# Gated delta-rule attention layer with a table-quantised feed-forward part

A Trainium2 kernel in Tile, and a series of changes to it. Each change is traced through the code, then its result is given.

The kernel normalises the input into `xnT`, then works through 32 supers (8 head groups by 4), each of 8 tiles of two 64-row chunks. `channel` projects with matmuls into two-bank `pp` tiles and applies a four-tap convolution and Silu. `norms`, `scores`, `invert`, `build` and `expand` prepare the triangular factors, `step` reads and updates the running state, and `project_out` applies the gate. Except for `expand`, a plain function, these are Python generators interleaved by the strings in `SLOTS`, `invert` by `next` and the others through `go` and `resume`, with the heap `due` holding those that yielded a wait. Tile orders the accesses and gives slots by tag, while `lut_pieces` fills `wgu_d` and `wd_d` for the feed-forward part.

## The inputs

The reference program's inputs, by name, type and shape:

~~~text
L0_attn_x: float32 [4, 1024, 256]
L0_attn_W_qkv: float32 [8192, 256]
L0_attn_W_z: float32 [4096, 256]
L0_attn_W_b: float32 [32, 256]
L0_attn_W_a: float32 [32, 256]
L0_attn_W_out: float32 [256, 4096]
L0_attn_conv_w: float32 [8192, 4]
L0_attn_dt_bias: float32 [32]
L0_attn_A_log: float32 [32]
L0_attn_norm_w: float32 [128]
L0_ffn_lut: float32 [16]
L0_ffn_gate_idx: int32 [688, 256]
L0_ffn_up_idx: int32 [688, 256]
L0_ffn_down_idx: int32 [256, 688]
~~~

## The kernel

This version passes the check below. Parts that the changes do not touch are left out, as marked.

~~~python
from contextlib import ExitStack
from heapq import heapify, heappop, heappush
from itertools import chain
import concourse.bass as bass
import concourse.tile as tile
from concourse import mybir
from concourse._compat import with_exitstack
F32 = mybir.dt.float32
I32 = mybir.dt.int32
AF = mybir.ActivationFunctionType
ALU = mybir.AluOpType
P = 128
B, S, HID = 4, 1024, 256
NK, NV, D = 16, 32, 128
KCONV = 4
H = KCONV - 1
KEY, VAL = NK * D, NV * D
NT = B * S
NTILE = NT // P
KC = HID // P
HG = 4
NG = NV // HG
MG = HG // 2
C = 64
NPAIR = B // 2
NCH = S // C
BT = 2 * C
SB = 8
NSB = NTILE // SB
BS = 32
INTER, NLUT = 688, 16
LN_EPS, RMS_EPS, NRM2_MIN = 1e-5, 1e-6, 1e-24
LOG1P_SERIES = 1 / 64
BIG = 1e30
PIECE = 344
END = object()
OUT_LAG = 5
COMPUTE = {
# ... lines 39 to 43 left out
I_TILES = [(i, min(P, INTER - i)) for i in range(0, INTER, P)]
def bc(ap, shape):
    return ap.to_broadcast(shape)
@with_exitstack
# ... lines 48 to 64 left out
):
    nc = tc.nc
    V, A, G_, T_ = nc.vector, nc.scalar, nc.gpsimd, nc.tensor
    const = ctx.enter_context(tc.tile_pool(name="const", bufs=1))
    big = ctx.enter_context(tc.tile_pool(name="big", bufs=1))
    dram = ctx.enter_context(tc.tile_pool(name="dram", bufs=1, space=bass.MemoryType.DRAM))
    psum = ctx.enter_context(tc.tile_pool(name="psum", bufs=4, space=bass.MemoryType.PSUM))
    psum2 = ctx.enter_context(tc.tile_pool(name="psum2", bufs=2, space=bass.MemoryType.PSUM))
    def bank(name):
        return psum.tile([P, 512], F32, tag="ps", name=name)
    def two_banks(name):
        return psum2.tile([P, 2, 512], F32, tag="pp", name=name)
    def filled(name, val, cols=P):
        t = const.tile([P, cols], F32, name=name)
        G_.memset(t, val)
        return t
    def select(t, base, mult, pattern, op=ALU.is_ge):
        G_.affine_select(
            out=t, in_=t, compare_op=op, fill=0.0, base=base, pattern=pattern, channel_multiplier=mult
        )
# ... lines 85 to 93 left out
    triuc = const.tile([P, C], F32, name="triuc")
# ... lines 95 to 98 left out
    above = const.tile([P, C], F32, name="above")
    G_.tensor_scalar(above, triuc, -1.0, BIG, ALU.add, ALU.mult)
    cw = const.tile([P, (2 * KEY + VAL) // P, KCONV], F32, name="cw")
    nc.sync.dma_start(cw, convw)
    nw = const.tile([P, 1], F32, name="nw")
    nc.sync.dma_start(nw, normw)
    lutb = const.tile([P, NLUT], F32, name="lutb")
    nc.sync.dma_start(lutb, lut.to_broadcast([P, NLUT]))
    xnT = big.tile([P, KC, B, H + S], F32, name="xnT")
    G_.memset(xnT[:, :, :, 0:H], 0.0)
    def by_rows(ps, rhs, ti):
        n, p = divmod(ti, NPAIR)
        for kc in range(KC):
            for ab in range(2):
                T_.matmul(
                    ps[ab * C : (ab + 1) * C, :],
                    lhsT=xnT[:, kc, 2 * p + ab, H + n * C : H + (n + 1) * C],
                    rhs=rhs(kc),
                    start=kc == 0,
                    stop=kc == KC - 1,
                )
    wgu_d = dram.tile([2, HID, INTER], F32, name="wgu_d")
    wd_d = dram.tile([INTER, HID], F32, name="wd_d")
    acc_d = dram.tile([NTILE, P, HID], F32, name="acc_d")
    DK = 6 * NTILE * HG
    dk_d = dram.tile([NG, P, DK], F32, name="dk_d")
    rows_d = dram.tile([NG, 2, NTILE * HG, C], F32, name="rows_d")
    def rows_of(t, n0, n, p, ab):
        r = (2 * p + ab) * S + n0 * C
        return t[r : r + n * C, :].rearrange("(n t) d -> t n d", t=C)
    def tile_rows(xt, p, ab):
        return xt.rearrange("q (n p) d -> q n p d", p=NPAIR)[ab * C : (ab + 1) * C, :, p, :]
    def layer_norm_stats(pool, src, n, tag):
        mv = pool.tile([P, n, 2], F32, tag=f"mv{tag}", name=f"mv{tag}")
        for i in range(n):
            st = pool.tile([P, 6], F32, tag=f"st{tag}", name=f"st{tag}")
            V.bn_stats(st, src(i))
            V.bn_aggr(mv[:, i, :], st)
        r = pool.tile([P, n], F32, tag=f"r{tag}", name=f"r{tag}")
        G_.tensor_scalar_add(r, mv[:, :, 1], LN_EPS)
        G_.tensor_tensor(r, r, bc(rsqrt, [P, n]), ALU.pow)
        return mv, r
    def normed_to(dst, src, mv, r, i):
        V.tensor_scalar(dst, src, mv[:, i, 0:1], r[:, i : i + 1], ALU.subtract, ALU.mult)
    def transposed(dst, srcs):
        for kc in range(KC):
            pt = bank("pt")
            for i, src in enumerate(srcs):
                T_.transpose(pt[:, i * P : (i + 1) * P], src[:, kc * P : (kc + 1) * P], ident)
            to = dst(kc)
            A.copy(to, pt if len(to.shape) == 2 else pt.rearrange("p (n b t) -> p n b t", n=2, b=B))
    with tc.tile_pool(name="pre", bufs=2) as pre, tc.tile_pool(name="gates", bufs=1) as gp:
        wb = gp.tile([P, KC, 2 * NV], F32, name="wb")
        nc.sync.dma_start(wb, wba.rearrange("(c p) n -> p c n", p=P))
        dtr = gp.tile([P, NV], F32, name="dtr")
        nc.sync.dma_start(dtr, dtb.to_broadcast([P, NV]))
        nea = gp.tile([P, NV], F32, name="nea")
        nc.sync.dma_start(nea, alog.to_broadcast([P, NV]))
        ba = gp.tile([P, 2 * NG, NTILE, HG], F32, name="ba")
        sel = []
        for ab in range(2):
            rows = gp.tile([P, P], F32, name=f"sel{ab}")
# ... lines 161 to 163 left out
        for s in range(NSB):
            xt = pre.tile([P, SB, HID], F32, name="xt")
# ... lines 166 to 184 left out
        GW = NTILE * HG
# ... lines 186 to 188 left out
        beta, y, u, w, d, l = (gp.tile([P, NG * GW], F32, name=f"gate{i}") for i in range(6))
        def heads(t):
            return bc(t.rearrange("p (g h) -> p g h", h=HG).unsqueeze(2), full)
        def by_group(t):
            return t.rearrange("p (g t h) -> p g t h", g=NG, h=HG)
# ... lines 194 to 212 left out
        dk = gp.tile([P, NG, DK], F32, name="dk")
        V.tensor_copy(dk[:, :, 3 * GW : 4 * GW], beta.rearrange("p (g x) -> p g x", g=NG))
        for gs in range(0, NG, 4):
# ... lines 216 to 234 left out
            rows = pre.tile([P, 4, P], F32, tag="rows", name="rows")
# ... lines 236 to 240 left out
    def lut_pieces(pool):
# ... lines 242 to 249 left out
        for src, dst, n, cols in jobs:
            ix = pool.tile([P, PIECE], I32, tag="lx", name="lx")
            w = pool.tile([P, PIECE], F32, tag="lw", name="lw")
            nc.sync.dma_start(ix[:n, :cols], src)
            for e in range(NLUT):
                t = pool.tile([P, PIECE], F32, tag="lt", name="lt") if e else None
# ... lines 256 to 263 left out
    with ExitStack() as main:
        w1 = main.enter_context(tc.tile_pool(name="w1", bufs=1))
        w2 = main.enter_context(tc.tile_pool(name="w2", bufs=2))
        sc = main.enter_context(tc.tile_pool(name="sc", bufs=1))
        sd = main.enter_context(tc.tile_pool(name="sd", bufs=5, space=bass.MemoryType.DRAM))
        pieces = lut_pieces(sc)
        def t4(name, bufs=1):
            return sc.tile([P, HG, P], F32, tag=name, name=name, bufs=bufs)
        h4 = [P, HG, P]
        def as4(ps):
            return ps.rearrange("p (h i) -> p h i", h=HG)
        NZ = 3
        zeroed = {}
        for name in ("ue", "ae"):
            zeroed[name] = [w1.tile(h4, F32, tag=f"{name}{i}", name=name) for i in range(NZ)]
            for t in zeroed[name]:
                G_.memset(t, 0.0)
        NQ = SB * HG * 2 // 4
        pads = [w1.tile([P, NQ, P], F32, tag=f"pad{i}", name="pad") for i in range(2)]
        for t in pads:
            G_.memset(t, 0.0)
        states = [w1.tile([P, 2, HG, P], F32, tag=f"S{p}", name="S") for p in range(NPAIR)]
        wsrc = wqkv.rearrange("(c p) (n i) -> p c n i", p=P, i=P)
        w_qk, w_v, w_z, w_o, dks = {}, {}, {}, {}, {}
        def load_qk(g):
            wq = w1.tile([P, KC, 2 * MG, P], F32, tag="wq", name="wq")
            for j, at in enumerate((MG * g, NK + MG * g)):
                for kc in range(KC):
                    nc.sync.dma_start(wq[:, kc, MG * j : MG * (j + 1), :], wsrc[:, kc, at : at + MG, :])
            w_qk[g] = wq
            dk = w2.tile([P, DK], F32, tag="dkm", name="dkm")
            nc.sync.dma_start(dk, dk_d[g])
            nth = NTILE * HG
            views = [dk[:, i * nth : (i + 1) * nth].rearrange("p (t h) -> p t h", h=HG) for i in range(4)]
            views.append(dk[:, 4 * nth :].rearrange("p (t a h) -> p t a h", a=2, h=HG))
            dks[g] = views
        def load_v(g):
            wv = w1.tile([P, KC, HG, P], F32, tag="wv", name="wv")
            at = 2 * NK + HG * g
            for kc in range(KC):
                nc.sync.dma_start(wv[:, kc, :, :], wsrc[:, kc, at : at + HG, :])
            w_v[g] = wv
        def load_z(g):
            rows = slice(g * HG * P, (g + 1) * HG * P)
            wzs = w1.tile([P, KC, HG * P], F32, tag="wzs", name="wzs")
            nc.sync.dma_start(wzs, wz[:, rows].rearrange("(c p) n -> p c n", p=P))
            w_z[g] = wzs
        def load_o(g):
            rows = slice(g * HG * P, (g + 1) * HG * P)
            wo = w1.tile([P, HG, HID], F32, tag="wo", name="wo")
            nc.sync.dma_start(wo, wout[rows, :].rearrange("(h p) n -> p h n", p=P))
            G_.tensor_scalar_mul(wo, wo, nw)
            w_o[g] = wo
        class Super:
            def __init__(self, n):
                self.g, self.s = divmod(n, NSB)
                self.t0 = self.s * SB
                self.first = self.s == 0
                self.last = self.s == NSB - 1
                self.qk, self.qku, self.vt, self.cores, self.rr, self.exp = {}, {}, {}, {}, {}, {}
        supers = [Super(n) for n in range(NG * NSB)]
        def channel(k, blk, n, far):
            last = k.last and blk == 1
            if n < 2 * MG:
                m, j = divmod(n, 2)
                if n == 0:
                    k.qk[blk] = [
                        w1.tile([P, 2, NPAIR, 2, 2, C], F32, tag=f"qk{i}", name=f"qk{i}", bufs=2)
                        for i in range(MG)
                    ]
                    if blk == 0:
                        k.qkd = sd.tile([SB, P, MG, 2, 2 * C], F32, tag="qkd", name="qkd")
                    if k.g not in w_qk:
                        load_qk(k.g)
                wt = w_qk[k.g][:, :, MG * j + m, :]
                ch = (NK if j else 0) + MG * k.g + m
                dst = k.qk[blk][m][:, :, :, 1 - j, :, :]
            else:
                h = n - 2 * MG
                if h == 0:
                    k.vt[blk] = [
                        w1.tile([P, 512], F32, tag="vt", name="vt", bufs=2 * HG) for _ in range(HG)
                    ]
                    if k.g not in w_v:
                        load_v(k.g)
                wt = w_v[k.g][:, :, h, :]
                ch = 2 * NK + HG * k.g + h
                dst = k.vt[blk][h].rearrange("p (n q a t) -> p n q a t", n=2, q=NPAIR, a=2)
            ps = two_banks("pp").rearrange("p q (a t) -> p (q a) t", a=2)
            c0 = (k.t0 // NPAIR + 2 * blk) * C
            for p in range(NPAIR):
                for kc in range(KC):
                    T_.matmul(
                        ps[:, 2 * p : 2 * p + 2, : H + BT],
                        lhsT=wt[:, kc, :],
                        rhs=xnT[:, kc, 2 * p : 2 * p + 2, c0 : c0 + H + BT],
                        start=kc == 0,
                        stop=kc == KC - 1,
                    )
            if last and k.g + 1 < NG:
                if n == 2 * MG - 1:
                    load_qk(k.g + 1)
                if n == 2 * MG + HG - 1:
                    load_v(k.g + 1)
            cv = sc.tile([P, B, BT], F32, tag="cv", name="cv", bufs=3)
            A.activation(cv, ps[:, :, H : H + BT], AF.Copy, scale=cw[:, ch, H : H + 1])
            yield far
            for i in reversed(range(H)):
                V.scalar_tensor_tensor(cv, ps[:, :, i : i + BT], cw[:, ch, i : i + 1], cv, ALU.mult, ALU.add)
                if i == H - 1:
                    yield 1
            yield 2
            A.activation(dst, cv.rearrange("p (q a) (n t) -> p n q a t", a=2, n=2), AF.Silu)
            if n < 2 * MG:
                nc.sync.dma_start(
                    k.qkd[4 * blk : 4 * blk + 4, :, m, 1 - j, :].rearrange("u p t -> p u t"),
                    dst.rearrange("p n q a t -> p (n q) (a t)"),
                )
        def norms(k, blk):
            if blk == 0:
                k.n2 = w2.tile([P, SB, MG, 2], F32, tag="n2", name="n2", bufs=5)
                k.cc = w2.tile([P, SB, HG], F32, tag="cc", name="cc", bufs=5)
                k.cd = w2.tile([P, SB, HG], F32, tag="cd", name="cd", bufs=5)
                k.ms = w2.tile([P, SB, HG], F32, tag="ms", name="ms", bufs=5)
                k.ltd = sd.tile([P, SB, HG, C], F32, tag="ltd", name="ltd")
                k.atd = sd.tile([P, SB, HG, C], F32, tag="atd", name="atd")
                k.vd, k.vtd = (sd.tile([P, BS, BS], F32, tag=f"vd{i}", name="vd") for i in range(2))
                k.nd = sd.tile([P, NQ, BS], F32, tag="nd", name="nd")
            us = slice(4 * blk, 4 * blk + 4)
            squares = []
            for m in range(MG):
                for j in range(2):
                    src = k.qk[blk][m][:, :, :, j, :, :].rearrange("p n q a t -> p (n q) (a t)")
                    sq = sc.tile([P, 4, P], F32, tag="sq", name="sq", bufs=4)
                    A.activation(sq, src, AF.Square)
                    squares.append(sq)
                yield
            ps = bank("pn")
            for q, sq in enumerate(squares):
                T_.matmul(
                    ps[q * BS : (q + 1) * BS, :],
                    lhsT=ones,
                    rhs=sq.rearrange("p i t -> p (i t)"),
                    start=True,
                    stop=True,
                )
            nT = sc.tile([P, 4, P], F32, tag="sq", name="nT", bufs=4)
            A.copy(nT, as4(ps))
            yield
            ps = bank("pn")
            for i in range(4):
                T_.transpose(as4(ps)[:, i, :], nT[:, i, :], ident)
            n2 = k.n2[:, us]
            V.tensor_scalar_max(
                n2.rearrange("p u m j -> p u (m j)"),
# ... lines 419 to 421 left out
            rk = w2.tile([P, 4, MG], F32, tag="rk", name="rk")
            V.reciprocal(rk, n2[:, :, :, 0])
            t0 = k.t0 + 4 * blk
            V.tensor_tensor(
                k.cc[:, us].rearrange("p u (m h) -> p u m h", h=2),
                dks[k.g][3][:, t0 : t0 + 4, :].rearrange("p u (m h) -> p u m h", h=2),
                bc(rk.unsqueeze(3), [P, 4, MG, 2]),
                ALU.mult,
            )
            V.scalar_tensor_tensor(
                k.cd[:, us], k.cc[:, us], 1.0, dks[k.g][1][:, t0 : t0 + 4, :], ALU.mult, ALU.mult
            )
        def roots(k):
            k.nnk = w2.tile([P, SB, MG], F32, tag="nnk", name="nnk", bufs=5)
            A.activation(k.nnk, k.n2[:, :, :, 0], AF.Sqrt)
            A.mul(k.nnk, k.nnk, -1.0)
            yield
        def scores(k, blk):
            us = [4 * blk + 2 * n for n in range(2)]
            sh = [P, 2, HG, C]
            dcs = []
            for u0 in us:
                th = (k.t0 + u0) * HG
                dc = sc.tile(sh, F32, tag="dc", name="dc", bufs=2)
                for ab in range(2):
                    src = rows_d[k.g, ab, th : th + 2 * HG, :].rearrange("r i -> (r i)").unsqueeze(0)
                    nc.sync.dma_start(
                        dc[ab * C : (ab + 1) * C].rearrange("p u h i -> p (u h i)"), src.to_broadcast([C, 2 * HG * C])
                    )
                dcs.append(dc)
            yield
            for u0, dc in zip(us, dcs):
                gcol = dks[k.g][2][:, k.t0 + u0 : k.t0 + u0 + 2, :].unsqueeze(3)
                G_.tensor_tensor(dc, dc, bc(gcol, sh), ALU.subtract)
                G_.tensor_tensor(dc, dc, bc(above.unsqueeze(1).unsqueeze(1), sh), ALU.add)
            yield
            for dc in dcs:
                A.activation(dc, dc, AF.Exp)
            yield 1
            for u0, dc in zip(us, dcs):
                G_.tensor_tensor(dc, dc, bc(k.cc[:, u0 : u0 + 2, :].unsqueeze(3), sh), ALU.mult)
            for n, (u0, dc) in enumerate(zip(us, dcs)):
                yield
                kkq = bank("kkq")
                kq5 = kkq.rearrange("p (u m j i) -> p u m j i", u=2, m=MG, j=2)
                for p in range(2):
                    for m in range(MG):
                        src = k.qk[blk][m][:, n, p]
                        for ab in range(2):
                            T_.matmul(
                                kq5[ab * C : (ab + 1) * C, p, m, :, :],
                                lhsT=src[:, 0, ab, :],
# ... lines 474 to 478 left out
                for name, j, dst in (("lT", 0, k.ltd), ("aT", 1, k.atd)):
                    o = sc.tile(sh, F32, tag=name, name=name)
# ... lines 481 to 487 left out
        def invert(k):
            lb = sc.tile([P, BS, BS], F32, tag="lb", name="lb")
# ... lines 490 to 493 left out
            v = sc.tile([P, BS, BS], F32, tag="v", name="v")
# ... lines 495 to 497 left out
            for j in range(BS - 1):
                w = BS - 1 - j
                sh = [P, j + 1, w]
                t = sc.tile([P, BS * BS // 4], F32, tag="rank1", name="rank1", bufs=2)
# ... lines 502 to 508 left out
        def build(k):
            pad1, pad2 = pads
            mt = sc.tile([P, NQ, BS], F32, tag="mt", name="mt")
# ... lines 512 to 528 left out
            for w in range(NQ):
                y, z = divmod(w, 4)
                T_.matmul(
                    ps[z * BS : (z + 1) * BS, y * P : (y + 1) * P],
                    lhsT=mt[:, w, :],
                    rhs=pad1[:, w, :],
                    start=True,
                    stop=True,
                )
            m1 = sc.tile([P, NQ, BS], F32, tag="m1", name="m1")
            A.copy(m1.rearrange("p (q y) j -> p y q j", q=4), ps.rearrange("p (y q j) -> p y q j", y=4, q=4))
            yield
            ps = bank("m2")
            for i in range(NQ):
                y, q = divmod(i, 4)
                g = 4 * q + y
                T_.matmul(
                    ps[q * BS : (q + 1) * BS, y * P : (y + 1) * P],
                    lhsT=m1[:, g, :],
                    rhs=pad2[:, g, :],
                    start=True,
                    stop=True,
                )
            nb = sc.tile([P, NQ, BS], F32, tag="mt", name="nb")
            A.activation(nb, ps.rearrange("p (w i) -> p w i", i=BS), AF.Copy, scale=-1.0)
            nc.sync.dma_start(k.nd, nb)
        def expand(k, u):
            at = (supers.index(k) * SB + u) % NZ
            ue, ae = (zeroed[name][at] for name in ("ue", "ae"))
            for q in range(4):
                rows = slice(q * BS, (q + 1) * BS)
                src = k.vd[q * BS + u * HG : q * BS + (u + 1) * HG, :, :]
                nc.sync.dma_start(ue[rows, :, rows], src.rearrange("h c i -> c h i"))
            for ab in range(2):
                a0 = ab * C
                lo, hi = slice(a0, a0 + BS), slice(a0 + BS, a0 + C)
                hb, w = divmod(u * HG, NQ)
                q = slice((2 * ab + hb) * BS, (2 * ab + hb + 1) * BS)
                nc.sync.dma_start(ue[lo, :, hi], k.nd[q, w : w + HG, :])
                half = slice(a0, a0 + C)
                nc.sync.dma_start(ae[half, :, half], k.atd[half, u, :, :])
            k.exp[u] = ue, ae
            qku = sc.tile([P, MG, 2, 2, C], F32, tag="qku", name="qku", bufs=2)
            nc.sync.dma_start(qku.rearrange("p m j a t -> p m j (a t)"), k.qkd[u])
            k.qku[u] = qku
        def step(k, u):
            blk, un = divmod(u, 4)
            n, p = divmod(un, 2)
            ti = k.t0 + u
            ex, _, _, _, el = dks[k.g]
            first = k.first and u < 2
            last = k.last and u >= SB - 2
            S_ = states[p]
            qk, vt = k.qku.pop(u), k.vt[blk]
            pv = bank("pv")
            for h in range(HG):
                T_.transpose(as4(pv)[:, h, :], vt[h][:, un * P : (un + 1) * P], ident)
            x0 = t4("x0")
            for m in range(MG):
                two = slice(2 * m, 2 * m + 2)
                A.activation(x0[:, two, :], as4(pv)[:, two, :], AF.Copy, scale=k.nnk[:, u, m : m + 1])
            yield
            if not first:
                got = []
                for j in range(2):
                    ps = bank("pkqs")
                    for m in range(MG):
                        two = slice(2 * m, 2 * m + 2)
                        for ab in range(2):
                            T_.matmul(
                                as4(ps)[ab * C : (ab + 1) * C, two, :],
                                lhsT=qk[:, m, j, ab, :],
                                rhs=S_[:, ab, two, :],
                                start=True,
                                stop=True,
                            )
                    got.append(ps)
                qs = t4("qs")
                for h in range(HG):
                    e = ex[:, ti, h : h + 1]
                    V.scalar_tensor_tensor(x0[:, h, :], as4(got[0])[:, h, :], e, x0[:, h, :], ALU.mult, ALU.add)
                    A.activation(qs[:, h, :], as4(got[1])[:, h, :], AF.Copy, scale=e)
            yield
            ue, ae = k.exp.pop(u)
            def applied(w, src, name):
                ps = bank(name)
                for h in range(HG):
                    T_.matmul(as4(ps)[:, h, :], lhsT=w[:, h, :], rhs=src[:, h, :], start=True, stop=True)
                return ps
            px = applied(ue, x0, "px")
            xs = t4("xs")
            A.activation(xs, as4(px), AF.Copy, scale=-1.0)
            if not last:
                pk = bank("pk")
                for m in range(MG):
                    T_.transpose(as4(pk)[:, m, :], qk[:, m, 0].rearrange("p a t -> p (a t)"), ident)
                kt = t4("kt")
                for h in range(HG):
                    A.activation(kt[:, h, :], as4(pk)[:, h // 2, :], AF.Copy, scale=k.cd[:, u, h : h + 1])
                if not first:
                    flat = S_.rearrange("p a h d -> p (a h) d")
                    decay = el[:, ti].rearrange("p a h -> p (a h)").unsqueeze(2)
                    G_.tensor_tensor(flat, flat, bc(decay, [P, 2 * HG, P]), ALU.mult)
            yield
            po = applied(ae, xs, "po")
            core = t4("core", OUT_LAG)
            if first:
                V.tensor_copy(core, as4(po))
            else:
                V.tensor_tensor(core, as4(po), qs, ALU.add)
            k.cores[u] = core
            yield
            junk = sc.tile([P, P], F32, tag="junk", name="junk")
            for h in range(HG):
                A.activation(junk, core[:, h, :], AF.Square, accum_out=k.ms[:, u, h : h + 1])
            yield
            if not last:
                pu = two_banks("pu")
                for h in range(HG):
                    for ab in range(2):
                        half = slice(ab * C, (ab + 1) * C)
                        T_.matmul(
                            as4(pu[:, ab])[:, h, :], lhsT=kt[half, h, :], rhs=xs[half, h, :], start=True, stop=True
                        )
                yield 2
                state = S_.rearrange("p a h d -> p (a h d)")
                if first:
                    V.tensor_copy(state, pu.rearrange("p a n -> p (a n)"))
                else:
                    V.tensor_tensor(state, pu.rearrange("p a n -> p (a n)"), state, ALU.add)
        def rms(k, blk):
            us = slice(4 * blk, 4 * blk + 4)
            rr = w2.tile([P, 4, HG], F32, tag="rr", name="rr", bufs=3)
            eq = w2.tile([P, 4, MG], F32, tag="eq", name="eq")
            V.tensor_scalar_mul(eq, k.n2[:, us, :, 1], RMS_EPS * D)
            V.scalar_tensor_tensor(
                rr.rearrange("p c (m h) -> p (c m) h", h=2),
                k.ms[:, us, :].rearrange("p c (m h) -> p (c m) h", h=2),
                1.0 / D,
                bc(eq.rearrange("p c m -> p (c m)").unsqueeze(2), [P, 4 * MG, 2]),
                ALU.mult,
                ALU.add,
            )
            V.reciprocal(rr, rr)
# ... lines 673 to 676 left out
        def project_out(k, u):
            end = k.last and u == SB - 1 and k.g + 1 < NG
            wzs = w_z[k.g]
            ti = k.t0 + u
            ac = sc.tile([P, HID], F32, tag="ac", name="ac", bufs=3)
            if k.g:
                nc.sync.dma_start(ac, acc_d[ti])
            pz = bank("pz")
            by_rows(pz, lambda kc: wzs[:, kc, :], ti)
            if end:
                load_z(k.g + 1)
            zs = t4("zs")
            A.activation(zs, as4(pz), AF.Silu)
            yield 1
            G_.tensor_tensor(zs, zs, bc(k.rr[u // 4][:, u % 4, :].unsqueeze(2), h4), ALU.mult)
# ... lines 692 to 710 left out
            if end:
                load_o(k.g + 1)
        def drain(*gens):
            for gen in gens:
                for _ in gen:
                    pass
        place, due, count = 0, [], 0
        def resume(gen):
            nonlocal count
            wait = next(gen, None)
            if wait:
                heappush(due, (place + wait, count, gen))
                count += 1
        def go(gen):
            nonlocal place
            late = [entry for entry in due if entry[2] is gen]
            while late:
                due.remove(late[0])
                heapify(due)
                resume(gen)
                late = [entry for entry in due if entry[2] is gen]
            if gen is not None:
                resume(gen)
            place += 1
            while due and due[0][0] <= place:
                resume(heappop(due)[2])
        load_qk(0)
        load_v(0)
        load_z(0)
        load_o(0)
        older, gated, started = None, None, {}
        def work(kind, n, *args):
            if not 0 <= n < len(supers):
                return None
            key = (kind, n, *args)
            if key not in started:
                started[key] = kind(supers[n], *args)
            return started[key]
        LQ = 2 * SB + 5
        LV = SB // 2
        SLOTS = [
            "A v1 O3 s N0 v1 T n J O4 N1 Z v2 B n N2 v1 U n s",
            "A v1 O3 N0 v1 T J O4 N1 r Z v2 B N2 q s v1 U",
            "A v1 O3 N0 v1 T J O4 N1 Z s v1 B N2 n v1 U",
            "b A O3 N0 T J O4 N1 Z s B N2 U b",
            "v1 A b O3 s N0 v1 T n J O4 N1 Z v2 B n N2 v1 U n s",
            "A v1 O3 N0 v1 T J O4 N1 r Z v2 B N2 q s v1 U",
            "A v1 O3 N0 v1 T J O4 N1 Z s v1 B N2 n v1 U",
            "A v1 O3 N0 v1 T J O4 N1 Z s v1 B N2 v1 U",
        ]
        NU = NTILE // 4
        row2 = [P, 2, HID]
        def raw(tag, bufs, shape=h4):
            return w1_or_sc[tag].tile(shape, F32, tag=tag, name=tag, bufs=bufs)
        w1_or_sc = {t: sc for t in ("sq", "dc", "lT", "aT", "cv", "x0", "core")}
        w1_or_sc.update({t: w1 for t in ("qk0", "qk1", "vt")})
        ffn = {}
        def begin_ffn():
# ... lines 769 to 781 left out
        def weights_ffn():
            ffn["wgu"] = [
                t.rearrange("p w i -> p (w i)")[:, : KC * INTER].rearrange("p (c i) -> p c i", c=KC) for t in pads
            ]
            for n in range(2):
                nc.sync.dma_start(ffn["wgu"][n], wgu_d[n].rearrange("(c p) i -> p c i", p=P))
        def last_ffn():
            flat = lambda t: t.rearrange("p " + " ".join("abcde"[: len(t.shape) - 1]) + " -> p (" + " ".join("abcde"[: len(t.shape) - 1]) + ")")
            hs = [raw("vt", 2 * HG, [P, 512]) for _ in range(2 * HG)] + [flat(raw("cv", 3, [P, B, BT])) for _ in range(3)]
            ffn["h"] = hs + [flat(raw("x0", 1))]
            ffn["y"] = [flat(raw("core", OUT_LAG)).rearrange("p (i d) -> p i d", d=HID) for _ in range(4)]
        def rows2(name, v, ring):
            pair = [ffn[name][(2 * v + i) % (2 * ring)] for i in range(2)]
            return pair, [pair[i // 2][:, i % 2, :] for i in range(4)]
        def chunk_rows(t, n, ab):
            return t.rearrange("(p b t) d -> b t p d", p=NPAIR, b=2)[ab, n * C : (n + 1) * C]
        def fetch(v):
            xt, _ = rows2("x", v, 4)
            acb, _ = rows2("a", v, 2)
            for i in range(2):
                for ab in range(2):
                    nc.sync.dma_start(xt[i][ab * C : (ab + 1) * C], chunk_rows(x, 2 * v + i, ab))
                at = 4 * v + 2 * i
                nc.sync.dma_start(acb[i], acc_d[at : at + 2].rearrange("t p d -> p t d"))
# ... lines 806 to 845 left out
        def down(v, i):
            _, y = rows2("y", v, 2)
            py = bank("py")
            for n, (_, k) in enumerate(I_TILES):
                T_.matmul(
                    py[:, :HID],
                    lhsT=ffn["h"][v % 2 * len(I_TILES) + n][:k, i * P : (i + 1) * P],
                    rhs=ffn["wd"][n // 4][:k, n % 4, :],
                    start=n == 0,
                    stop=n == len(I_TILES) - 1,
                )
            A.copy(y[i], py[:, :HID])
        def ended(v, tiles):
            _, y = rows2("y", v, 2)
            xp, xt = rows2("x", v, 4)
            mv, r = layer_norm_stats(w2, lambda i: y[tiles[i]], len(tiles), f"d{len(tiles)}")
            yield
            for n, i in enumerate(tiles):
                normed_to(y[i], y[i], mv, r, n)
                G_.tensor_add(xt[i], xt[i], y[i])
                if i % 2:
                    for ab in range(2):
                        nc.sync.dma_start(chunk_rows(out, 2 * v + i // 2, ab), xp[i // 2][ab * C : (ab + 1) * C])
            yield
        def early_ffn():
            begin_ffn()
            gens = [prepared(v) for v in range(2)]
            for gen in gens:
                next(gen)
            yield
            for gen in gens:
                while next(gen, END) is not END:
                    yield
            gens = [prepared(v) for v in range(2, 4)]
            weights_ffn()
            for gen in gens:
                next(gen)
            yield
            for two in range(5):
                for gen in gens:
                    next(gen, None)
                yield
        EARLY = len(supers) * SB - 16
        early = early_ffn()
        units = [(k, u) for k in supers for u in range(SB)]
        with tc.manual_schedule(engines=COMPUTE):
            for s in range(-LQ, len(units)):
                n, i = divmod(s, SB)
                nq, iq = divmod(s + LQ, SB)
                nv, iv = divmod(s + LV, SB)
                gens = {}
                newer = step(*units[s]) if s >= 0 else None
                for c in "01234":
                    gens["N" + c], gens["O" + c] = newer, older
                gens["J"] = older
                gens["T"] = gens["U"] = gated
                gated = project_out(*units[s - OUT_LAG]) if s >= OUT_LAG else None
                gens["Z"] = gated
                if 0 <= nv < len(supers):
                    gens["A"] = channel(supers[nv], iv // 4, 2 * MG + iv % 4, 2)
                if nq < len(supers):
                    gens["B"] = channel(supers[nq], iq // 4, iq % 4, 1)
                inv = work(invert, nq - 1 if iq >= 4 else nq - 2)
                made = work(build, nq - 2)
                root = [work(rms, *divmod(s // 4 - 1, 2))] + ([work(roots, n + 1)] if i == 4 else [])
                ahead = units[s + 1] if 0 <= s + 1 < len(units) else None
                if ahead and ahead[1]:
                    expand(*ahead)
                for name in SLOTS[iq].split():
                    c = name[0]
                    if c == "v":
                        for _ in range(int(name[1:]) if inv else 0):
                            next(inv, None)
                        continue
                    block = 2 * nq + iq // 4 - (iq % 4 != 2 or c == "s")
                    if c in "rq":
                        for gen in filter(None, root[: 1 if c == "r" else 2]):
                            resume(gen)
                        continue
                    if c == "n":
                        gen = work(norms, *divmod(block, 2))
                    elif c == "s":
                        gen = work(scores, *divmod(block, 2))
                    elif c == "b":
                        gen = made
                    else:
                        gen = gens.get(name)
                    go(gen)
                    if name == "O4":
                        next(pieces, None)
                        if ahead and not ahead[1]:
                            expand(*ahead)
                if inv and iq == 2:
                    drain(inv)
                older = newer
                if s >= EARLY:
                    next(early, None)
            drain(older)
            drain(rms(supers[-1], 1))
            drain(*(gen for _, _, gen in sorted(due)))
            drain(early)
# ... lines 947 to 949 left out
            while rest or part:
                for gen in rest[:2]:
                    if next(gen, END) is END:
                        rest.remove(gen)
                if part and next(part, END) is END:
                    part = None
            for v in range(NU):
                nxt = gate_up(v + 1) if v + 1 < NU else None
                side = [ended(v - 1, range(4))] if v else []
                if 4 <= v + 2 < NU:
                    side.append(prepared(v + 2))
                    next(side[-1])
                side = chain(*side)
                if nxt:
                    next(nxt)
                for i in range(4):
                    down(v, i)
                    next(side, None)
                    if not nxt:
                        drain(ended(v, [i]))
                while nxt and next(nxt, END) is not END:
                    next(side, None)
                drain(side)
def kernel(
# ... lines 974 to 987 left out
):
# ... lines 989 to 1009 left out
    for name, v in ins.items():
        v = np.ascontiguousarray(v)
        arrays[f"in_{name}"] = v
        args.append(
            nc.dram_tensor(f"in_{name}", v.shape, mybir.dt.from_np(v.dtype), kind="ExternalInput").ap()
        )
    args.append(nc.dram_tensor("out_y", (NT, HID), F32, kind="ExternalOutput").ap())
# ... lines 1017 to 1021 left out
~~~

## The check

Each version is built for the chip and then run in the instruction-level simulator with its race detector on. The run must end, and the outputs must be finite and agree with the reference within bounds. A version can fail by a data race (a PSUM bank conflict among them), a semaphore race, a deadlock, NaN or inf, wrong values, a read of memory that it has not written, or a refusal by the build. The simulator fills memory that was never written with NaN and refuses most reads of bytes that still belong to an earlier tile. Tile gives a tile its slot at its first write; tiles of one tag take their slots in the order in which the code first writes them, while other ready work may be reordered; a deadlock over slots is found when the kernel is built.

## Change 1, to the kernel above

~~~diff
--- before.py
+++ after.py
@@ -383,7 +383,7 @@
             if blk == 0:
                 k.n2 = w2.tile([P, SB, MG, 2], F32, tag="n2", name="n2", bufs=5)
                 k.cc = w2.tile([P, SB, HG], F32, tag="cc", name="cc", bufs=5)
-                k.cd = w2.tile([P, SB, HG], F32, tag="cd", name="cd", bufs=5)
+                k.ncd = w2.tile([P, SB, HG], F32, tag="ncd", name="ncd", bufs=5)
                 k.ms = w2.tile([P, SB, HG], F32, tag="ms", name="ms", bufs=5)
                 k.ltd = sd.tile([P, SB, HG, C], F32, tag="ltd", name="ltd")
                 k.atd = sd.tile([P, SB, HG, C], F32, tag="atd", name="atd")
@@ -429,7 +429,7 @@
                 ALU.mult,
             )
             V.scalar_tensor_tensor(
-                k.cd[:, us], k.cc[:, us], 1.0, dks[k.g][1][:, t0 : t0 + 4, :], ALU.mult, ALU.mult
+                k.ncd[:, us], k.cc[:, us], -1.0, dks[k.g][1][:, t0 : t0 + 4, :], ALU.mult, ALU.mult
             )
         def roots(k):
             k.nnk = w2.tile([P, SB, MG], F32, tag="nnk", name="nnk", bufs=5)
@@ -619,12 +619,13 @@
             xs = t4("xs")
             A.activation(xs, as4(px), AF.Copy, scale=-1.0)
             if not last:
+                yg = t4("yg")
+                V.tensor_tensor(yg, as4(px), bc(k.ncd[:, u, :].unsqueeze(2), h4), ALU.mult)
                 pk = bank("pk")
                 for m in range(MG):
                     T_.transpose(as4(pk)[:, m, :], qk[:, m, 0].rearrange("p a t -> p (a t)"), ident)
-                kt = t4("kt")
-                for h in range(HG):
-                    A.activation(kt[:, h, :], as4(pk)[:, h // 2, :], AF.Copy, scale=k.cd[:, u, h : h + 1])
+                kt = sc.tile([P, MG, P], F32, tag="kt", name="kt")
+                A.copy(kt, as4(pk)[:, :MG, :])
                 if not first:
                     flat = S_.rearrange("p a h d -> p (a h) d")
                     decay = el[:, ti].rearrange("p a h -> p (a h)").unsqueeze(2)
@@ -644,11 +645,12 @@
             yield
             if not last:
                 pu = two_banks("pu")
-                for h in range(HG):
+                for m in range(MG):
+                    two = slice(2 * m, 2 * m + 2)
                     for ab in range(2):
                         half = slice(ab * C, (ab + 1) * C)
                         T_.matmul(
-                            as4(pu[:, ab])[:, h, :], lhsT=kt[half, h, :], rhs=xs[half, h, :], start=True, stop=True
+                            as4(pu[:, ab])[:, two, :], lhsT=kt[half, m, :], rhs=yg[half, two, :], start=True, stop=True
                         )
                 yield 2
                 state = S_.rearrange("p a h d -> p (a h d)")
@@ -749,14 +751,14 @@
         LQ = 2 * SB + 5
         LV = SB // 2
         SLOTS = [
-            "A v1 O3 s N0 v1 T n J O4 N1 Z v2 B n N2 v1 U n s",
-            "A v1 O3 N0 v1 T J O4 N1 r Z v2 B N2 q s v1 U",
-            "A v1 O3 N0 v1 T J O4 N1 Z s v1 B N2 n v1 U",
+            "A v1 O3 s v1 N0 v1 T n J O4 N1 v2 Z B n N2 U n s",
+            "A O3 N0 T J O4 N1 v2 r Z B N2 q s U",
+            "A v1 O3 v1 N0 v2 T J O4 N1 v2 Z s B N2 n U",
             "b A O3 N0 T J O4 N1 Z s B N2 U b",
-            "v1 A b O3 s N0 v1 T n J O4 N1 Z v2 B n N2 v1 U n s",
-            "A v1 O3 N0 v1 T J O4 N1 r Z v2 B N2 q s v1 U",
-            "A v1 O3 N0 v1 T J O4 N1 Z s v1 B N2 n v1 U",
-            "A v1 O3 N0 v1 T J O4 N1 Z s v1 B N2 v1 U",
+            "v1 A b O3 s v1 N0 v1 T n J O4 N1 v2 Z B n N2 U n s",
+            "A O3 N0 T J O4 N1 v2 r Z B N2 q s U",
+            "A v1 O3 v1 N0 v1 T J O4 N1 v2 Z s B N2 n U",
+            "A v1 O3 v1 N0 v2 T J O4 N1 v2 Z s B N2 U",
         ]
         NU = NTILE // 4
         row2 = [P, 2, HID]
@@ -904,7 +906,7 @@
                 if 0 <= nv < len(supers):
                     gens["A"] = channel(supers[nv], iv // 4, 2 * MG + iv % 4, 2)
                 if nq < len(supers):
-                    gens["B"] = channel(supers[nq], iq // 4, iq % 4, 1)
+                    gens["B"] = channel(supers[nq], iq // 4, iq % 4, 0 if s < -LV and iq % 2 else 1)
                 inv = work(invert, nq - 1 if iq >= 4 else nq - 2)
                 made = work(build, nq - 2)
                 root = [work(rms, *divmod(s // 4 - 1, 2))] + ([work(roots, n + 1)] if i == 4 else [])
@@ -932,7 +934,8 @@
                         gen = gens.get(name)
                     go(gen)
                     if name == "O4":
-                        next(pieces, None)
+                        if s >= 0:
+                            next(pieces, None)
                         if ahead and not ahead[1]:
                             expand(*ahead)
                 if inv and iq == 2:
~~~

The change moves the key decay from `kt` into a new `yg`, pairs heads in the state matmuls, reorders `SLOTS`, starts `pieces` at `s >= 0`, and passes `far` 0 to some early `channel` calls. Two things are to be checked: whether `-1.0` in `ncd` gives `yg` the sign and scale `pu` needs, and whether `resume` runs every `channel` generator to its end.

`k.ncd` is `cc` times -1.0 times the `dks[k.g][1]` factor, so `yg` is `px` times minus the old `k.cd`. The old product was `kt` scaled by `cd` against `xs`, which is minus `px`. The factor belongs to one row and head and moves from one operand's row to the other's, and heads `2 * m` and `2 * m + 1` share one key block. Sign and scale of `pu` hold.

`resume` runs `wait = next(gen, None)` and pushes the generator only under `if wait:`. The first yield of `channel` is `yield far`. At `s` = -20, `nq` is 0 and `iq` is 1, so `far` is 0, which is false: the generator is not pushed. `gens` is rebuilt at each step, so nothing resumes it, and its taps, its Silu and its store are never traced.

That call has `n` = 1, so `j` = 1 and `dst` is index 0 of `qk0`; the call with `n` = 0 wrote index 1 only. At `s` = -19 the slot `n` has `block` 0 and starts `norms(supers[0], 0)`. Its first `A.activation(sq, src, AF.Square)` reads index 0 of `qk0`, bytes left from pools such as `gates` that closed before `w1` opened.

Verdict: it reads memory that it has not written, or goes out of bounds.

Result: the version read memory that it had not written, or went out of bounds.

~~~text
RuntimeError: Attempt to read data for sbuf tensor qk0_658 (id: 91) accessed memory that's potentially conflicting with
  - gate5_524 (line 189, id: 72)
  - dk_544 (line 213, id: 73)
~~~

## Change 2, to the kernel above

This one passes the check and is taken as given; a later change starts from it.

~~~diff
--- before.py
+++ after.py
@@ -367,11 +367,17 @@
                     load_v(k.g + 1)
             cv = sc.tile([P, B, BT], F32, tag="cv", name="cv", bufs=3)
             A.activation(cv, ps[:, :, H : H + BT], AF.Copy, scale=cw[:, ch, H : H + 1])
-            yield far
-            for i in reversed(range(H)):
-                V.scalar_tensor_tensor(cv, ps[:, :, i : i + BT], cw[:, ch, i : i + 1], cv, ALU.mult, ALU.add)
-                if i == H - 1:
-                    yield 1
+            if far:
+                yield far
+                for i in reversed(range(H)):
+                    V.scalar_tensor_tensor(cv, ps[:, :, i : i + BT], cw[:, ch, i : i + 1], cv, ALU.mult, ALU.add)
+                    if i == H - 1:
+                        yield 1
+            else:
+                for i in reversed(range(H)):
+                    t = w1.tile([P, 512], F32, tag="vt", name="tap", bufs=2 * HG).rearrange("p (b t) -> p b t", b=B)
+                    A.activation(t, ps[:, :, i : i + BT], AF.Copy, scale=cw[:, ch, i : i + 1])
+                    G_.tensor_add(cv, cv, t)
             yield 2
             A.activation(dst, cv.rearrange("p (q a) (n t) -> p n q a t", a=2, n=2), AF.Silu)
             if n < 2 * MG:
@@ -383,7 +389,7 @@
             if blk == 0:
                 k.n2 = w2.tile([P, SB, MG, 2], F32, tag="n2", name="n2", bufs=5)
                 k.cc = w2.tile([P, SB, HG], F32, tag="cc", name="cc", bufs=5)
-                k.cd = w2.tile([P, SB, HG], F32, tag="cd", name="cd", bufs=5)
+                k.ncd = w2.tile([P, SB, HG], F32, tag="ncd", name="ncd", bufs=5)
                 k.ms = w2.tile([P, SB, HG], F32, tag="ms", name="ms", bufs=5)
                 k.ltd = sd.tile([P, SB, HG, C], F32, tag="ltd", name="ltd")
                 k.atd = sd.tile([P, SB, HG, C], F32, tag="atd", name="atd")
@@ -429,7 +435,7 @@
                 ALU.mult,
             )
             V.scalar_tensor_tensor(
-                k.cd[:, us], k.cc[:, us], 1.0, dks[k.g][1][:, t0 : t0 + 4, :], ALU.mult, ALU.mult
+                k.ncd[:, us], k.cc[:, us], -1.0, dks[k.g][1][:, t0 : t0 + 4, :], ALU.mult, ALU.mult
             )
         def roots(k):
             k.nnk = w2.tile([P, SB, MG], F32, tag="nnk", name="nnk", bufs=5)
@@ -619,12 +625,13 @@
             xs = t4("xs")
             A.activation(xs, as4(px), AF.Copy, scale=-1.0)
             if not last:
+                yg = t4("yg")
+                V.tensor_tensor(yg, as4(px), bc(k.ncd[:, u, :].unsqueeze(2), h4), ALU.mult)
                 pk = bank("pk")
                 for m in range(MG):
                     T_.transpose(as4(pk)[:, m, :], qk[:, m, 0].rearrange("p a t -> p (a t)"), ident)
-                kt = t4("kt")
-                for h in range(HG):
-                    A.activation(kt[:, h, :], as4(pk)[:, h // 2, :], AF.Copy, scale=k.cd[:, u, h : h + 1])
+                kt = sc.tile([P, MG, P], F32, tag="kt", name="kt")
+                A.copy(kt, as4(pk)[:, :MG, :])
                 if not first:
                     flat = S_.rearrange("p a h d -> p (a h) d")
                     decay = el[:, ti].rearrange("p a h -> p (a h)").unsqueeze(2)
@@ -644,11 +651,12 @@
             yield
             if not last:
                 pu = two_banks("pu")
-                for h in range(HG):
+                for m in range(MG):
+                    two = slice(2 * m, 2 * m + 2)
                     for ab in range(2):
                         half = slice(ab * C, (ab + 1) * C)
                         T_.matmul(
-                            as4(pu[:, ab])[:, h, :], lhsT=kt[half, h, :], rhs=xs[half, h, :], start=True, stop=True
+                            as4(pu[:, ab])[:, two, :], lhsT=kt[half, m, :], rhs=yg[half, two, :], start=True, stop=True
                         )
                 yield 2
                 state = S_.rearrange("p a h d -> p (a h d)")
@@ -749,14 +757,14 @@
         LQ = 2 * SB + 5
         LV = SB // 2
         SLOTS = [
-            "A v1 O3 s N0 v1 T n J O4 N1 Z v2 B n N2 v1 U n s",
-            "A v1 O3 N0 v1 T J O4 N1 r Z v2 B N2 q s v1 U",
-            "A v1 O3 N0 v1 T J O4 N1 Z s v1 B N2 n v1 U",
+            "A v1 O3 s v1 N0 v1 T n J O4 N1 v2 Z B n N2 U n s",
+            "A O3 N0 T J O4 N1 v2 r Z B N2 q s U",
+            "A v1 O3 v1 N0 v2 T J O4 N1 v2 Z s B N2 n U",
             "b A O3 N0 T J O4 N1 Z s B N2 U b",
-            "v1 A b O3 s N0 v1 T n J O4 N1 Z v2 B n N2 v1 U n s",
-            "A v1 O3 N0 v1 T J O4 N1 r Z v2 B N2 q s v1 U",
-            "A v1 O3 N0 v1 T J O4 N1 Z s v1 B N2 n v1 U",
-            "A v1 O3 N0 v1 T J O4 N1 Z s v1 B N2 v1 U",
+            "v1 A b O3 s v1 N0 v1 T n J O4 N1 v2 Z B n N2 U n s",
+            "A O3 N0 T J O4 N1 v2 r Z B N2 q s U",
+            "A v1 O3 v1 N0 v1 T J O4 N1 v2 Z s B N2 n U",
+            "A v1 O3 v1 N0 v2 T J O4 N1 v2 Z s B N2 U",
         ]
         NU = NTILE // 4
         row2 = [P, 2, HID]
@@ -904,7 +912,7 @@
                 if 0 <= nv < len(supers):
                     gens["A"] = channel(supers[nv], iv // 4, 2 * MG + iv % 4, 2)
                 if nq < len(supers):
-                    gens["B"] = channel(supers[nq], iq // 4, iq % 4, 1)
+                    gens["B"] = channel(supers[nq], iq // 4, iq % 4, 0 if s < -LV and iq % 2 else 1)
                 inv = work(invert, nq - 1 if iq >= 4 else nq - 2)
                 made = work(build, nq - 2)
                 root = [work(rms, *divmod(s // 4 - 1, 2))] + ([work(roots, n + 1)] if i == 4 else [])
@@ -932,7 +940,8 @@
                         gen = gens.get(name)
                     go(gen)
                     if name == "O4":
-                        next(pieces, None)
+                        if s >= 0:
+                            next(pieces, None)
                         if ahead and not ahead[1]:
                             expand(*ahead)
                 if inv and iq == 2:
~~~

## Change 3, on top of change 2

~~~diff
--- before.py
+++ after.py
@@ -755,6 +755,7 @@
                 started[key] = kind(supers[n], *args)
             return started[key]
         LQ = 2 * SB + 5
+        PIECES = 1, 0, 1, 4, 1, 0, 1, 0
         LV = SB // 2
         SLOTS = [
             "A v1 O3 s v1 N0 v1 T n J O4 N1 v2 Z B n N2 U n s",
@@ -940,8 +941,7 @@
                         gen = gens.get(name)
                     go(gen)
                     if name == "O4":
-                        if s >= 0:
-                            next(pieces, None)
+                        next(pieces, None)
                         if ahead and not ahead[1]:
                             expand(*ahead)
                 if inv and iq == 2:
~~~

The change defines `PIECES` without using it and removes the `s >= 0` condition, so `pieces` is resumed once at every `O4`, from `s = -LQ` on. Two things are to be checked: whether the `lut_pieces` work fits among the early `channel` taps without a slot deadlock, and whether one resumption per step completes `wgu_d` and `wd_d` before they are read.

From `s` = -21 to -5 the odd `iq` steps start eight `channel` calls with `far` 0, so 24 `tap` tiles pass through the 8 slots of `vt`. Each is written on `A` and read once, by the `G_.tensor_add(cv, cv, t)` traced right after it; for its slot a tap waits only for the add of the tap eight before. `k.vt` follows from `s` = -4. `lut_pieces` takes `lx`, `lw` and `lt` from `sc`, tags that no other printed line uses, and one generator fixes their order wherever its resumptions fall. The two share no slot, and each slot wait points to an instruction traced earlier, so no circle closes.

`O4` stands once in each of the eight strings of `SLOTS`. `EARLY` is 256 - 16 = 240, so `next(early, None)`, which leads to `begin_ffn` and `weights_ffn`, first runs at the end of step 240. By then `pieces` has been resumed 262 times, against 241 in the version it starts from, and at each step from 0 the lead is 21. Every table write is traced no later than there, and the readers have not moved. `PIECES` is never read.

Verdict: it passes the check.

Result: the version passed the check.

## Change 4, to the kernel above

~~~diff
--- before.py
+++ after.py
@@ -384,6 +384,7 @@
                 k.n2 = w2.tile([P, SB, MG, 2], F32, tag="n2", name="n2", bufs=5)
                 k.cc = w2.tile([P, SB, HG], F32, tag="cc", name="cc", bufs=5)
                 k.cd = w2.tile([P, SB, HG], F32, tag="cd", name="cd", bufs=5)
+                k.cs = w2.tile([P, SB, HG // 2], F32, tag="cs", name="cs", bufs=5)
                 k.ms = w2.tile([P, SB, HG], F32, tag="ms", name="ms", bufs=5)
                 k.ltd = sd.tile([P, SB, HG, C], F32, tag="ltd", name="ltd")
                 k.atd = sd.tile([P, SB, HG, C], F32, tag="atd", name="atd")
@@ -431,6 +432,10 @@
             V.scalar_tensor_tensor(
                 k.cd[:, us], k.cc[:, us], 1.0, dks[k.g][1][:, t0 : t0 + 4, :], ALU.mult, ALU.mult
             )
+            for ab in range(2):
+                nc.sync.dma_start(
+                    k.cs[(1 - ab) * C : (2 - ab) * C, us, :], k.cd[ab * C : (ab + 1) * C, us, HG // 2 :]
+                )
         def roots(k):
             k.nnk = w2.tile([P, SB, MG], F32, tag="nnk", name="nnk", bufs=5)
             A.activation(k.nnk, k.n2[:, :, :, 0], AF.Sqrt)
@@ -566,7 +571,9 @@
                 q = slice((2 * ab + hb) * BS, (2 * ab + hb + 1) * BS)
                 nc.sync.dma_start(ue[lo, :, hi], k.nd[q, w : w + HG, :])
                 half = slice(a0, a0 + C)
-                nc.sync.dma_start(ae[half, :, half], k.atd[half, u, :, :])
+                oth = slice(C - a0, P - a0)
+                nc.sync.dma_start(ae[half, : HG // 2, half], k.atd[half, u, : HG // 2, :])
+                nc.sync.dma_start(ae[oth, HG // 2 :, half], k.atd[half, u, HG // 2 :, :])
             k.exp[u] = ue, ae
             qku = sc.tile([P, MG, 2, 2, C], F32, tag="qku", name="qku", bufs=2)
             nc.sync.dma_start(qku.rearrange("p m j a t -> p m j (a t)"), k.qkd[u])
@@ -610,32 +617,53 @@
                     A.activation(qs[:, h, :], as4(got[1])[:, h, :], AF.Copy, scale=e)
             yield
             ue, ae = k.exp.pop(u)
-            def applied(w, src, name):
-                ps = bank(name)
-                for h in range(HG):
-                    T_.matmul(as4(ps)[:, h, :], lhsT=w[:, h, :], rhs=src[:, h, :], start=True, stop=True)
-                return ps
-            px = applied(ue, x0, "px")
+            def applied(w, src, name, across):
+                pair = [bank(name) for _ in range(2)]
+                for i in range(HG // 2):
+                    for n in range(2):
+                        h = n * HG // 2 + i
+                        for ab in range(2):
+                            at = ab * C
+                            to = C - at if n else at
+                            row, col = (at, to) if across else (to, at)
+                            T_.matmul(
+                                as4(pair[n])[col : col + C, i, :],
+                                lhsT=w[row : row + C, h, at : at + C],
+                                rhs=src[row : row + C, h, :],
+                                start=True,
+                                stop=True,
+                            )
+                return pair
+            px = applied(ue, x0, "px", True)
             xs = t4("xs")
-            A.activation(xs, as4(px), AF.Copy, scale=-1.0)
+            for n in range(2):
+                two = slice(n * HG // 2, (n + 1) * HG // 2)
+                A.activation(xs[:, two, :], as4(px[n])[:, : HG // 2, :], AF.Copy, scale=-1.0)
             if not last:
-                pk = bank("pk")
-                for m in range(MG):
-                    T_.transpose(as4(pk)[:, m, :], qk[:, m, 0].rearrange("p a t -> p (a t)"), ident)
+                pk = as4(px[0])[:, HG // 2 :, :]
+                T_.transpose(pk[:, 0, :], qk[:, 0, 0].rearrange("p a t -> p (a t)"), ident)
+                for ab in range(2):
+                    T_.matmul(
+                        pk[(1 - ab) * C : (2 - ab) * C, 1, :], lhsT=qk[:, 1, 0, ab, :], rhs=ident, start=True, stop=True
+                    )
                 kt = t4("kt")
                 for h in range(HG):
-                    A.activation(kt[:, h, :], as4(pk)[:, h // 2, :], AF.Copy, scale=k.cd[:, u, h : h + 1])
+                    n, i = divmod(h, HG // 2)
+                    c = k.cs[:, u, i : i + 1] if n else k.cd[:, u, i : i + 1]
+                    A.activation(kt[:, h, :], pk[:, n, :], AF.Copy, scale=c)
                 if not first:
                     flat = S_.rearrange("p a h d -> p (a h) d")
                     decay = el[:, ti].rearrange("p a h -> p (a h)").unsqueeze(2)
                     G_.tensor_tensor(flat, flat, bc(decay, [P, 2 * HG, P]), ALU.mult)
             yield
-            po = applied(ae, xs, "po")
+            po = applied(ae, xs, "po", False)
             core = t4("core", OUT_LAG)
-            if first:
-                V.tensor_copy(core, as4(po))
-            else:
-                V.tensor_tensor(core, as4(po), qs, ALU.add)
+            for n in range(2):
+                two = slice(n * HG // 2, (n + 1) * HG // 2)
+                if first:
+                    V.tensor_copy(core[:, two, :], as4(po[n])[:, : HG // 2, :])
+                else:
+                    V.tensor_tensor(core[:, two, :], as4(po[n])[:, : HG // 2, :], qs[:, two, :], ALU.add)
             k.cores[u] = core
             yield
             junk = sc.tile([P, P], F32, tag="junk", name="junk")
@@ -648,7 +676,11 @@
                     for ab in range(2):
                         half = slice(ab * C, (ab + 1) * C)
                         T_.matmul(
-                            as4(pu[:, ab])[:, h, :], lhsT=kt[half, h, :], rhs=xs[half, h, :], start=True, stop=True
+                            as4(pu[:, 1 - ab if h >= HG // 2 else ab])[:, h, :],
+                            lhsT=kt[half, h, :],
+                            rhs=xs[half, h, :],
+                            start=True,
+                            stop=True,
                         )
                 yield 2
                 state = S_.rearrange("p a h d -> p (a h d)")
~~~

The change splits the matmuls of `applied` into 64-row blocks over two banks and keeps the upper two heads' `xs`, `kt` and `ae` rows with halves exchanged. Two things are to be checked: whether `ue`, `ae`, `cs`, `kt`, `xs` and `pu` agree on which half each block occupies, and whether `pk` can share `px[0]`'s bank without disturbing values still to be read.

For heads 2 and 3, `applied(ue, x0, "px", True)` takes rows `at` to partitions `C - at`, so `xs` has its halves exchanged. `cs`, `pk[:, 1, :]` and `ae[oth, HG // 2 :, half]` exchange theirs too, and `po` has `row` = `to`, `col` = `at`, which restores the order. Rows `ab` of `kt` and `xs` then hold the other chunk, and bank `1 - ab` of `pu` is that chunk's. The halves agree.

`pk` is columns 256 to 511 of `px[0]`, whose own heads fill 0 to 255. By the Trainium skill's PSUM page, a starting matmul clears status bits over the bank and no data, and nothing accumulates here. Sharing holds.

What decides is the row tiles of `pu`. The matmul with `h` = 1, `ab` = 1 contracts partitions 64 to 127 into `pu[:, 1]`, columns 128 to 255. Next, `h` = 2, `ab` = 0 contracts partitions 0 to 63 into `pu[:, 1]`, columns 256 to 383. Both write all 128 partitions. The later one waits only for `A`'s copies into `kt` and `xs`, traced before either. The same page says different row tiles may not access one bank at once and that software must order them; nothing does, so the writes collide.

Verdict: it fails with a data race.

Result: the version failed with a data race.

~~~text
PsumBankConflict: PSUM bank conflict (core 0): PE WRITE(pu_1730) and the earlier PE WRITE(pu_1730) both use PSUM bank 5, partitions 0-31, and nothing orders them: the earlier instruction is PE instruction #487 and engine PE is only synchronized with PE instructions through #467. PSUM collision: two Tensor Engine matmuls from different row tiles (stationary operands at SBUF partitions 64 and 0, tiling mode 64x128) write the same PSUM bank quadrant (partitions 0-127 and 0-127) without ordering. The PE array runs different row tiles of one tiling mode concurrently; on trn2 this is NRT error 1004 (PSUM_COLLISION) at 4 or more fp32 columns per matmul and silently wrong sums at 1-2 columns. Order the two with a semaphore wait, or put them on different banks. (neuron-cc's scheduler fences such pairs, in a pass concourse does not run; Tile serializes the accesses to each PSUM bank.)
[cut]
~~~
